# A change to a kernel

A Trainium2 kernel in raw Bass. Each change is traced through the code before it is run; then its result is given, and at the end why.

## The inputs

From the reference program:

~~~python
kernel_name = 'mk_gnn_preln_d2_gnn_r32_9a9099'
~~~

The reference program's inputs, by name, type and shape:

~~~text
x: float32 [50000, 128]
src: int32 [100000]
dst: int32 [100000]
edge_attr_64: float32 [1650000, 64]
L0_gnn_Wl1: float32 [128, 128]
L0_gnn_bl1: float32 [128]
L0_gnn_Wr1: float32 [128, 128]
L0_gnn_Wlh: float32 [2, 128, 128]
L0_gnn_blh: float32 [2, 128]
L0_gnn_Wrh: float32 [2, 128, 128]
L1_gnn_W: float32 [128, 128]
L1_gnn_att_src: float32 [128]
L1_gnn_att_dst: float32 [128]
L1_gnn_bias: float32 [128]
L1_gnn_We: float32 [64, 128]
L1_gnn_be: float32 [128]
~~~

## The kernel

This version passes the check below. Parts that the changes do not touch are left out, as marked.

~~~python
import concourse.bass as bass
from concourse import mybir
from contextlib import ExitStack
F32 = mybir.dt.float32
BF16 = mybir.dt.bfloat16
I32 = mybir.dt.int32
ALU = mybir.AluOpType
ACT = mybir.ActivationFunctionType
AX = mybir.AxisListType
P = 128
N = 50000
E = 100000
D = 128
TILE = 2 * P
NG = -(-N // TILE)
NPAD = NG * TILE
TAIL = N - (NG - 1) * TILE
BEYOND = 1 << 20
NW = 3
SG = 4
NSG = NG // SG
SW = 2 * SG + 1
WG = 8
GW = 2 * WG + 1
GROUPS = -(-NG // WG)
LAST_W = 2 * (NG - (GROUPS - 1) * WG) + 1
NWIN = (GROUPS - 1) * GW + LAST_W
GROUP_ROWS = WG // 2
RUN = 5 * P
FRONT = P
HWIN = 5
GJ = SG * TILE // P
GTAIL = N - (NSG - 1) * SG * TILE
GR = 7
GAHEAD = 5
MOVES = 8
MOVES_S = 9
HALF = NG // 2
UNROLL = 12
WRING = UNROLL // SG * SW
MRING = 2 * SW
RING = 4
DEEP = 12
GRING = UNROLL // SG
NRING = 6
OWN = 7
NT = -(-N // P)
NE = -(-E // P)
TAIL_T = N - (NT - 1) * P
NAT_P, NAT = 125, 800
CW = 132
FAR = float(1 << 18)
NOWHERE = -1000.0
BIG = 2.0 ** 126
CUT = 2.0 ** 100
LAYERS = 3
SP = 3
EP = (E // (RUN + 1) + 2) * (RUN + 1)
# ... lines 59 to 80 left out
    def at(self, d):
        return Step(self.i, self.off + d)
    def uses(self, ring):
        return self.off // ring if self.i is None else (UNROLL // ring) * self.i + self.off // ring
def steps(eng, late, body):
    for t in range(NG + late):
        body(Step(None, t))
def ahead(s, d):
    return [s.at(k) for k in range(d + 1)] if s.i is None and s.t == 0 else [s.at(d)]
def gathered(q, n):
    return sum(NW - (t % WG > 0) for t in range(q, n, DEEP))
def columns(g, w):
    if w == 0 and g.m == 0:
        return P, TILE
    if w == NW - 1 and (g.m == WG - 1 or g.last):
        return 0, P
    return 0, TILE
def part_columns(k, w):
    n = 2 * k + w
    return (P, TILE) if n == 0 else (0, P) if n == SW - 1 else (0, TILE)
def group_at(g):
    return g if g < GR else NSG - 1 if g == GR else g - 1
def wait(eng, sem, value):
    if not isinstance(value, int) or value > 0:
        eng.wait_ge(sem, value)
class Count:
    def __init__(self, sem):
        self.sem, self.base, self.per, self.i, self.n = sem, 0, 0, 0, 0
    def begin(self, per, i):
        self.per, self.i, self.n = per, i, 0
    def inc(self, instruction, by=1):
        instruction.then_inc(self.sem, by)
        self.n += by
    def now(self):
        return self.at(self.n)
    def at(self, n):
        return self.i * self.per + (self.base + n)
    def end(self, steps):
        assert self.n == self.per, (self.n, self.per)
        self.base += self.per * steps
def build(nc, x, src, dst, wl1, bl1, wr1, wlh, blh, wrh, w_gat, att_s, att_d, bias, out):
    ctx = ExitStack()
    with ctx:
        def sb(name, shape, dt=F32):
            return ctx.enter_context(nc.sbuf_tensor(name, shape, dt))
        def sem(name):
            return ctx.enter_context(nc.semaphore(name))
        tab = [nc.dram_tensor(f"tab{i}", [NPAD, D], F32).ap() for i in range(2)]
        turned = [nc.dram_tensor(f"turned{i}", [NG * P, TILE], F32).ap() for i in range(2)]
        inv_d = nc.dram_tensor("inv_d", [NG, TILE], F32).ap()
        packed = nc.dram_tensor("packed", [FRONT + NG * RUN + P], I32).ap()
        gen_h = nc.dram_tensor("gen_h", [NT * P, CW], F32).ap()
        gen_s = nc.dram_tensor("gen_s", [NT * P, CW], F32).ap()
        edges = [nc.dram_tensor(f"edges{i}", [EP], I32).ap() for i in range(2)]
        tab_c = nc.dram_tensor("tab_c", [NPAD, CW], F32).ap()
        x1_d = nc.dram_tensor("x1_d", [NPAD, D], F32).ap()
# ... lines 137 to 192 left out
        low_i = sb("low_i", [HALF, HWIN, P], I32)
        src_i = sb("src_i", [HALF, HWIN, P], I32)
        after = sb("after", [HALF, HWIN, P])
        is_tail = sb("is_tail", [HALF, 2, P], I32)
        filled = sb("filled", [HALF, HWIN, P])
        dst_f = sb("dst_f", [HALF, HWIN, P])
        src_f = sb("src_f", [HALF, HWIN, P])
        half_n = sb("half_n", [HALF, 4])
        over = sb("over", [HALF, 4])
# ... lines 202 to 212 left out
        flag = sb("flag", [1, 1], I32)
        idx = sb("idx", [P, GROUPS * GW], I32)
        dcol = sb("dcol", [P, GROUPS * GW])
        rows = sb("rows", [P, WRING, CW])
# ... lines 217 to 283 left out
        bank = [ctx.enter_context(nc.psum_tensor(f"bank{i}", [P, 512], F32)) for i in range(8)]
# ... lines 285 to 292 left out
        def pair(bk, w=D, stride=D):
            return bk[:, 0:2 * stride].rearrange("p (j w) -> p j w", j=2)[:, :, 0:w]
        names = ("const_g const_v prep_v prep_ld nat_ld src_ld nxt_ld wt_ld row_ld run_ld "
# ... lines 296 to 298 left out
                 "st3 x1_v x1b_v stx0 stx1 "
                 "one_v turn cl0 cl1 cl2 cl3 cl4 cl5 cl6 cl7 cl8 cl9 cl10 cl11 cx0 cx1 cx2 cx3 cx4 cx5 cut_v sc_a zm_done "
                 "mx_v mt_a fs_v pf_a br_done hs_v pr_a t1_v "
                 "pv_done res_v cd_v bn_v out0 out1 out2 out3 zrow flag_v flag_ps wg_cp flag_rdy "
                 "ge_v ge_a ge_m gn_v gn_a "
                 "gn_m low_g edge_st prep_seq turn_v turn_s chain_v chain_ps shift_g").split()
        S = {n: sem(n) for n in names}
# ... lines 306 to 308 left out
        S.update((n, S[of]) for n, of in zip(general, main, strict=True))
        row_ld = [sem(f"row_ld{q}") for q in range(DEEP)]
        def rows_there(eng, g, ph):
            eng.wait_ge(row_ld[g.q], 16 * ((ph - 1) * gathered(g.q, NG) + gathered(g.q, g.t + 1)))
        def own_there(eng, g, ph):
            if ph == 1:
                eng.wait_ge(S["oc_a"], g.t + 1)
            else:
                eng.wait_ge(S[f"ol{g.v}"], 16 * ((ph - 2) * (NG // OWN) + g.uses(OWN) + 1))
        block = ctx.enter_context(nc.Block())
        def pair_rows(a, t):
            return a[t * TILE:(t + 1) * TILE, :].rearrange("(p j) d -> p j d", j=2)
        def kept(ph, t, ring):
            return (ph - 1) * NG + max(t - ring + 1, 0)
        def node_rows(a, t):
            return a[bass.ds(t * TILE, TILE), :].rearrange("(j p) d -> p j d", j=2)
# ... lines 325 to 331 left out
            def load_g(g):
                n = GTAIL // GJ if group_at(g) == NSG - 1 else P
                at = group_at(g) * SG * TILE
                eng.dma_start(x_g[0:n, g % GR, :], x[at:at + n * GJ, :].rearrange("(p j) d -> p (j d)", j=GJ)
                              ).then_inc(S[f"xg{g % GR}"], 16)
# ... lines 337 to 379 left out
            def load_x(s):
                ld = S[f"x_ld{s.r}"]
                if s.last:
                    eng.dma_start(xin[0:TAIL // 2, s.r, :, :],
                                  x[N - TAIL:N, :].rearrange("(p j) d -> p j d", j=2)).then_inc(ld, 16)
                else:
                    eng.dma_start(xin[:, s.r, :, :], pair_rows(x, s.t)).then_inc(ld, 16)
# ... lines 387 to 391 left out
                def load(g):
                    if ph > 1:
                        wait(eng, S["dense_done"], kept(ph, g.t, OWN))
                        eng.dma_start(own_t[:, g.v, :], turned[(ph - 1) % 2][g.t * P:(g.t + 1) * P, :]
                                      ).then_inc(S[f"ol{g.v}"], 16)
                    wait(eng, S["t_v"], kept(ph, g.t, RING))
                    eng.dma_start(inv_b[:, g.r, :], inv_d[g.t, :].partition_broadcast(P)
                                  ).then_inc(S[f"il{g.r}"], 16)
# ... lines 400 to 446 left out
        def gpsimd_program(eng):
# ... lines 448 to 464 left out
            eng.memset(g_new[:, :], 0.0).then_inc(S["low_g"], 1)
            eng.memset(g_node[:, :], 0.0).then_inc(S["low_g"], 1)
            eng.memset(g_x[:, :], 0.0).then_inc(S["low_g"], 1)
            eng.memset(g_init[:, :, :], 0.0).then_inc(S["low_g"], 1)
            eng.wait_ge(S["low_g"], 8)
            eng.affine_select(out=low[:, :], in_=low[:, :], compare_op=ALU.is_ge, fill=1.0,
                              base=0, pattern=[[1, P]], channel_multiplier=-1).then_inc(S["low_g"], 1)
            eng.memset(g_init[:, 1, D + 1:D + 2], -BIG).then_inc(S["low_g"], 1)
            eng.memset(g_node[:, D:D + 1], 1.0).then_inc(S["low_g"], 1)
            eng.wait_ge(S["prep_v"], 1)
            for q in range(2):
                eng.indirect_dma_start(out=row_d[:, q, :], out_offset=None,
                                       in_=dst.rearrange("(p a) -> p a", a=NAT),
                                       in_offset=bass.IndirectOffsetOnAxis(ap=row_i[:, q:q + 1], axis=0)
                                       ).then_inc(S["row_ld"], 16)
            eng.wait_ge(S["prep_v"], 2)
            eng.wait_ge(S["edge_st"], 64)
            view = [a.rearrange("(p a) -> p a", a=RUN + 1) for a in edges]
            for q in range(2):
                for a, to in zip(view, (run_s, run_d)):
                    eng.indirect_dma_start(out=to[:, q, :], out_offset=None, in_=a,
                                           in_offset=bass.IndirectOffsetOnAxis(ap=start_i[:, q:q + 1], axis=1)
                                           ).then_inc(S["run_ld"], 16)
            eng.wait_ge(S["net_v"], 1)
            eng.wait_ge(S["front_d"], 32)
            eng.dma_start(packed[FRONT:FRONT + NG * RUN].rearrange("(u e) -> u e", u=HALF),
                          word[:, :, :].rearrange("u q e -> u (q e)")).then_inc(S["pk_st"], 16)
            eng.wait_ge(S["pk_st"], 16)
            blocks = packed.rearrange("(p a) -> p a", a=P)
            to = [head[:, k, :] for k in range(4)] + [tail[:, 0, :], tail[:, 1, :], head[:, 4, :]]
            for k in range(7):
                eng.indirect_dma_start(out=to[k], out_offset=None, in_=blocks,
                                       in_offset=bass.IndirectOffsetOnAxis(ap=slice_i[:, k:k + 1], axis=1)
                                       ).then_inc(S["win_ld"], 16)
            eng.wait_ge(S["flag_rdy"], 1)
            ok = eng.value_load(flag[0:1, 0:1], min_val=0, max_val=1)
            with eng.If(ok):
                fast_gpsimd(eng)
            with eng.Else():
                general_gpsimd(eng)
        def fast_gpsimd(eng):
            eng.wait_ge(S["zrow"], 1)
            eng.wait_ge(S["idx_g"], 1)
            for ph in range(1, LAYERS + 2):
                ka = (ph - 1) * NG
                if ph == 1:
                    for g in range(GR):
                        eng.wait_ge(S[f"hg{g}"], 16 * len(range(g, NSG, GR)))
                for r in range(RING):
                    wait(eng, S[f"st{r}"], 16 * ((ph - 1) * NG // RING))
                table = tab[(ph - 1) % 2] if ph <= LAYERS else tab_c
                width = D if ph <= LAYERS else CW
                def gathers(s):
                    if not s.there:
                        return
                    if ph <= LAYERS:
                        wait(eng, S["agg_done"], ka + s.t - DEEP + 1)
                    else:
                        wait(eng, S["pv_done"], s.t - DEEP + 1)
                    if s.i is not None:
                        eng.sem_inc(S["turn"], 1)
                    for w in s.new:
                        eng.indirect_dma_start(out=rows[:, s.win[w], 0:width], out_offset=None, in_=table,
                                               in_offset=bass.IndirectOffsetOnAxis(
                                                   ap=idx[:, s.w + w:s.w + w + 1], axis=0),
                                               bounds_check=NPAD - 1, oob_is_err=False
                                               ).then_inc(row_ld[s.q], 16)
                if ph == LAYERS + 1:
                    eng.wait_ge(S["agg_done"], LAYERS * NG)
                steps(eng, 0, gathers)
        def scalar_program(eng):
            def weights():
                for n in range(7):
                    eng.wait_ge(S["wt_ps"], n + 1)
                    to = wcat[:, n // 2, (n % 2) * D:(n % 2 + 1) * D] if n < 6 else w_t[:, :]
                    eng.activation(to, bank[n][:, 0:P], ACT.Copy).then_inc(S["wt_cp"], 1)
                eng.activation(wg[:, 0:D], w_raw[:, 6, :], ACT.Copy).then_inc(S["wt_cp"], 1)
                eng.wait_ge(S["wt_ps"], 8)
                eng.activation(wg[:, D:D + 2], bank[0][:, 0:2], ACT.Copy).then_inc(S["wg_cp"], 1)
            for g in range(NSG + 1):
                if g == GAHEAD:
                    weights()
                if g < NSG:
                    eng.wait_ge(S["ln_v"], g + 1)
                    eng.activation(std[:, g % 2, :], mv[:, g % 2, :, 1], ACT.Sqrt, bias=eps[:, 0:1]
                                   ).then_inc(S["ln_a"], 1)
                o = g - 1
                if o >= 0:
                    eng.wait_ge(S["nmr_v"], o + 1)
                    for j in range(GJ):
                        a = eng.activation(x_g[:, o % GR, j * D:(j + 1) * D], x_g[:, o % GR, j * D:(j + 1) * D],
                                           ACT.Relu, bias=nmr[:, o % 2, j:j + 1], scale=rstd[:, o % 2, j:j + 1])
                    a.then_inc(S["h_a"], 1)
            eng.wait_ge(S["flag_rdy"], 1)
            ok = eng.value_load(flag[0:1, 0:1], min_val=0, max_val=1)
            with eng.If(ok):
                fast_scalar(eng)
            with eng.Else():
                general_scalar(eng)
        def fast_scalar(eng):
            def norm_scale(g, k):
                eng.wait_ge(S["ln_v"], k + 1)
                eng.activation(std[:, g.b, 0:2], mv[:, g.b, 0:2, 1], ACT.Sqrt, bias=eps[:, 0:1]
                               ).then_inc(S["ln_a"], 1)
            def norm(g, k, to, tile, at):
                eng.wait_ge(S["nmr_v"], k + 1)
                for j in range(2):
                    a = eng.activation(to[:, j, :], tile[:, at, j, :], ACT.Relu,
                                       bias=nmr[:, g.b, j:j + 1], scale=rstd[:, g.b, j:j + 1])
                a.then_inc(S["h_a"], 1)
            def store_t(o, ph, done):
                eng.wait_ge(done, max(ph - 1, 0) * NG + o.t + 1)
                eng.dma_start(turned[ph % 2][o.t * P:(o.t + 1) * P, :], new_t[:, o.v, :]).then_inc(S[f"sq{o.v}"], 16)
            def store_h(o, ph, done):
                eng.wait_ge(done, max(ph - 1, 0) * NG + o.t + 1)
                eng.dma_start(pair_rows(tab[ph % 2], o.t), new_h[:, o.r, :, :]).then_inc(S[f"st{o.r}"], 16)
            for ph in range(1, LAYERS):
                ka = (ph - 1) * NG
                def phase(s):
                    for o in ahead(s, 2):
                        if ph == 1 and o.there:
                            eng.wait_ge(S["ot_done"], o.t + 1)
                            wait(eng, S["dense_done"], o.t - OWN + 1)
                            eng.activation(own_t[:, o.v, :].rearrange("p (n j) -> p j n", j=2),
                                           pair(ps_own[o.b], D, D), ACT.Copy).then_inc(S["oc_a"], 1)
                    o = s.at(-4)
                    if o.there:
                        eng.wait_ge(S["dense_done"], ka + o.t + 1)
                        wait(eng, S["tr_done"], kept(ph, o.t, OWN))
                        wait(eng, S[f"sq{o.v}"], 16 * ((ph - 1) * (NG // OWN) + o.uses(OWN)))
                        eng.activation(new_t[:, o.v, :], ps_zz[ph][o.t % len(ps_zz[ph])][:, 0:TILE], ACT.Identity,
                                       bias=b_col[:, ph - 1:ph]).then_inc(S["z_a"], 1)
                    o = s.at(-8)
                    if o.there:
                        eng.wait_ge(S["tr_done"], ka + o.t + 1)
                        wait(eng, S[f"st{o.r}"], 16 * ((ph - 1) * (NG // RING) + o.uses(RING)))
                        eng.activation(new_h[:, o.r, :, :], pair(ps_n[o.b], D, D), ACT.Copy).then_inc(S["n_cp"], 1)
                        store_t(o, ph, S["l_v"])
                    if s.at(-9).there:
                        store_h(s.at(-9), ph, S["n_cp"])
                steps(eng, 9, phase)
            ka = (LAYERS - 1) * NG
            for v in range(OWN):
                eng.wait_ge(S[f"sq{v}"], 16 * (LAYERS - 1) * (NG // OWN))
            for r in range(RING):
                eng.wait_ge(S[f"st{r}"], 16 * (LAYERS - 1) * (NG // RING))
            def phase_3(s):
                o = s.at(-4)
                if o.there:
                    eng.wait_ge(S["dense_done"], ka + o.t + 1)
                    wait(eng, S["x1_v"], o.t - 1)
                    eng.activation(act[:, o.b, :, :], pair(ps_zz[LAYERS][o.b], D, D), ACT.Copy).then_inc(S["z_a"], 1)
                if s.at(-5).there:
                    norm_scale(s.at(-5), NSG + s.t - 5)
                o = s.at(-6)
                if o.there:
                    wait(eng, S["tr_done"], ka + o.t - 1)
                    norm(o, NSG + o.t, h_c[:, o.b, :, :], x1, o.r)
                o = s.at(-8)
                if o.there:
                    eng.wait_ge(S["tr_done"], ka + o.t + 1)
                    wait(eng, S["wg_done"], o.t - 1)
                    eng.activation(h_t[:, o.b, :], ps_n[o.b][:, 0:TILE], ACT.Copy).then_inc(S["ht_cp"], 1)
                o = s.at(-10)
                if o.there:
                    eng.wait_ge(S["wg_done"], o.t + 1)
                    eng.wait_ge(S[f"st{o.r}"], 16 * ((LAYERS - 1) * (NG // RING) + o.uses(RING)))
                    eng.activation(g_c[:, o.r, :, 0:D + 2], pair(ps_g[o.b], D + 2, TILE), ACT.Copy
                                   ).then_inc(S["g_cp"], 1)
                o = s.at(-11)
                if o.there:
                    eng.wait_ge(S["g_cp"], o.t + 1)
                    eng.dma_start(pair_rows(tab_c, o.t), g_c[:, o.r, :, :]).then_inc(S[f"st{o.r}"], 16)
            eng.wait_ge(S["one_v"], 1)
            steps(eng, 11, phase_3)
            def phase_c(s):
                if s.there:
                    eng.wait_ge(S["cut_v"], s.t + 1)
                    rows_there(eng, s, LAYERS + 1)
                    wait(eng, S["zm_done"], s.t - SG - 2)
                    for w in s.new:
                        a, b = columns(s, w)
                        m = eng.activation(score[:, s.mw[w], a:b], cut[:, s.win[w], a:b], ACT.Identity,
                                           bias=rows[:, s.win[w], D:D + 1])
                    m.then_inc(S["sc_a"], 1)
                o = s.at(-1)
                if o.there:
                    eng.wait_ge(S["mx_v"], o.t + 1)
                    wait(eng, S["br_done"], o.uses(SG) - 1)
                    eng.activation(node_of[:, o.n, :], ps_z[o.t % 3][:, :], ACT.Identity, scale=1.0 / CUT,
                                   bias=ones[:, 0:1]).then_inc(S["mt_a"], 1)
                    if s.k == 0:
                        eng.wait_ge(S["fs_v"], 10 * o.uses(SG) + 5)
                        eng.activation(pself[:, :], dself[:, :], ACT.Exp).then_inc(S["pf_a"], 1)
                o = s.at(-7)
                if o.there:
                    eng.wait_ge(S["hs_v"], 4 * o.uses(SG) + 4)
                    wait(eng, S["pv_done"], o.t - SG - 2)
                    for w in o.parts:
                        a, b = part_columns(o.k, w)
                        m = eng.activation(prob[:, o.mw[w], a:b], cut[:, o.win[w], a:b], ACT.Exp,
                                           bias=ed[:, o.g, 2 * o.k + w:2 * o.k + w + 1])
                    m.then_inc(S["pr_a"], 1)
            for b in range(2):
                eng.wait_ge(S[f"stx{b}"], 16 * (NG // 2))
            steps(eng, 7, phase_c)
        def tensor_program(eng):
            eng.wait_ge(S["const_g"], 4)
            eng.wait_ge(S["prep_ld"], 1)
            eng.transpose(bank[7][:, 0:NAT_P], first[:, :], ident[0:NAT_P, 0:NAT_P]).then_inc(S["first_ps"], 1)
            eng.wait_ge(S["wt_ld"], 16 * 15)
            for n in range(7):
                eng.transpose(bank[n][:, 0:P], w_raw[:, n, :], ident[:, :]).then_inc(S["wt_ps"], 1)
            eng.wait_ge(S["wt_cp"], 8)
            eng.matmul(bank[0][:, 0:2], w_t[:, :], att[:, :], start=True, stop=True).then_inc(S["wt_ps"], 1)
            eng.wait_ge(S["shift_g"], GROUP_ROWS)
            eng.wait_ge(S["chain_v"], 1)
            for k in range(1, GROUP_ROWS):
                m = eng.matmul(bank[1][0:HALF, 3 * k:3 * k + 3], shift_m[:, k - 1, :], carry[:, :], start=True, stop=True)
            m.then_inc(S["chain_ps"], 1)
            eng.wait_ge(S["flag_v"], 1)
            eng.matmul(bank[1][0:1, 0:8], ones[:, 0:1], stat[:, :], start=True, stop=True).then_inc(S["flag_ps"], 1)
            eng.wait_ge(S["end_v"], 1)
            for to, of in ((bank[2], src_f), (bank[3], dst_f)):
                for k in range(HWIN):
                    m = eng.transpose(to[:, k * HALF:(k + 1) * HALF], of[:, k, :], ident[0:HALF, 0:HALF])
            m.then_inc(S["ix_ps"], 1)
            eng.wait_ge(S["flag_rdy"], 1)
            ok = eng.value_load(flag[0:1, 0:1], min_val=0, max_val=1)
            with eng.If(ok):
                fast_tensor(eng)
            with eng.Else():
                general_tensor(eng)
        def fast_tensor(eng):
            eng.wait_ge(S["wg_cp"], 1)
            eng.wait_ge(S["idx_g"], 2)
            def sums(s, ph):
                eng.wait_ge(S["mask_done"], (ph - 1) * NG + s.t + 1)
                wait(eng, S["sum_v"], kept(ph, s.t, len(ps_agg[ph])))
                rows_there(eng, s, ph)
                to = ps_agg[ph][s.t % len(ps_agg[ph])]
                for w, a, b in ((1, 0, TILE), (0, 0, P), (2, P, TILE)):
                    c = a if w == 1 else P - a
                    m = eng.matmul(to[:, a:b], rows[:, s.win[w], 0:D], mask[:, s.mw[w], c:c + b - a],
                                   start=(w == 1), stop=(w == 2))
                m.then_inc(S["agg_done"], 1)
            for ph in range(1, LAYERS):
                ka = (ph - 1) * NG
                def phase(s):
                    for o in ahead(s, 3):
                        if ph == 1 and o.there:
                            eng.wait_ge(S[f"x_ld{o.r}"], 16 * (o.uses(RING) + 1))
# ... lines 717 to 723 left out
                    if o.there:
# ... lines 725 to 727 left out
                        to = ps_zz[ph][o.t % len(ps_zz[ph])][:, 0:TILE]
                        eng.matmul(to, wcat[:, ph - 1, D:2 * D], own_t[:, o.v, :], start=True, stop=False)
                        eng.matmul(to, wcat[:, ph - 1, 0:D], agg_t[:, o.r, :], start=False, stop=True
                                   ).then_inc(S["dense_done"], 1)
                    o = s.at(-7)
                    if o.there:
                        eng.wait_ge(S["l_v"], ka + o.t + 1)
                        wait(eng, S["n_cp"], kept(ph, o.t, 2))
                        for j in range(2):
                            m = eng.transpose(ps_n[o.b][:, j * P:(j + 1) * P],
                                              new_t[:, o.v, :].rearrange("p (n j) -> p j n", j=2)[:, j, :],
                                              ident[:, :])
                        m.then_inc(S["tr_done"], 1)
                steps(eng, 7, phase)
                if ph == 1:
                    eng.wait_ge(S["oc_a"], NG)
                    eng.wait_ge(S["sum_v"], NG)
                    eng.wait_ge(S["z_a"], NG)
            ka = (LAYERS - 1) * NG
            eng.wait_ge(S["sum_v"], ka)
            eng.wait_ge(S["z_a"], ka)
            eng.wait_ge(S["n_cp"], ka)
            eng.wait_ge(S["b_v"], 1)
            def phase_3(s):
                if s.there:
                    sums(s, LAYERS)
                o = s.at(-3)
                if o.there:
                    own_there(eng, o, LAYERS)
                    eng.wait_ge(S["t_v"], ka + o.t + 1)
                    eng.wait_ge(S["z_a"], kept(LAYERS, o.t, 2))
                    to = ps_zz[LAYERS][o.b]
                    eng.matmul(to[:, 0:TILE], ones_b[0:SP, :], b_row[:, :, :].rearrange("p j d -> p (j d)"),
                               start=True, stop=False)
                    for j in range(2):
                        of_j = to[:, j * D:(j + 1) * D]
                        eng.matmul(of_j, own_t[:, o.v, :].rearrange("p (n j) -> p j n", j=2)[:, j, :],
                                   wcat[:, LAYERS - 1, D:2 * D], start=False, stop=False)
                        m = eng.matmul(of_j, agg_t[:, o.r, :].rearrange("p (n j) -> p j n", j=2)[:, j, :],
                                       wcat[:, LAYERS - 1, 0:D], start=False, stop=(j == 1))
                    m.then_inc(S["dense_done"], 1)
                o = s.at(-7)
                if o.there:
                    eng.wait_ge(S["h_a"], NSG + o.t + 1)
                    wait(eng, S["ht_cp"], o.t - 1)
                    for j in range(2):
                        m = eng.transpose(ps_n[o.b][:, j * P:(j + 1) * P], h_c[:, o.b, j, :], ident[:, :])
                    m.then_inc(S["tr_done"], 1)
                o = s.at(-9)
                if o.there:
                    eng.wait_ge(S["ht_cp"], o.t + 1)
                    wait(eng, S["g_cp"], o.t - 1)
                    for j in range(2):
                        m = eng.matmul(ps_g[o.b][:, j * TILE:j * TILE + D + 2], h_t[:, o.b, j * P:(j + 1) * P],
                                       wg[:, :], start=True, stop=True)
                    m.then_inc(S["wg_done"], 1)
            steps(eng, 9, phase_3)
            eng.wait_ge(S["g_cp"], NG)
            eng.wait_ge(S["sum_v"], LAYERS * NG)
            eng.wait_ge(S["ht_cp"], NG)
            eng.wait_ge(S["z_a"], LAYERS * NG)
            def phase_c(s):
                if s.there:
                    eng.wait_ge(S["sc_a"], s.t + 1)
                    wait(eng, S["mt_a"], s.t - 2)
                    for j in range(2):
                        for n in range(2):
                            m = eng.transpose(ps_z[s.t % 3][:, j * TILE + n * P:j * TILE + (n + 1) * P],
                                              score[:, s.mw[j + n], (1 - n) * P:(2 - n) * P], ident[:, :])
                    m.then_inc(S["zm_done"], 1)
                o = s.at(-8)
                if o.there:
                    eng.wait_ge(S["pr_a"], o.t + 1)
                    wait(eng, S["res_v"], o.t - SG + 1)
                    for j in range(2):
                        for n in range(2):
                            m = eng.matmul(ps_o[o.k][:, j * TILE:j * TILE + D + 3],
                                           prob[:, o.mw[j + n], (1 - n) * P:(2 - n) * P],
                                           rows[:, o.win[j + n], 0:D + 3], start=(n == 0), stop=(n == 1))
                    m.then_inc(S["pv_done"], 1)
                o = s.at(-1)
                if o.there and s.k == 0:
                    eng.wait_ge(S["mt_a"], o.t + 1)
                    eng.wait_ge(S["fs_v"], 10 * o.uses(SG) + 10)
                    wait(eng, S["hs_v"], 4 * o.uses(SG))
                    for w in range(SW):
                        for h in (w - 1, w):
                            if 0 <= h < 2 * SG:
                                f = o.at(h // 2 - SG + 1)
                                at = (h % 2) * TILE + (w - h) * P
                                m = eng.matmul(ps_e[:, 6 * w:6 * w + 6], node_of[:, f.n, at:at + P],
                                               adm_b[:, h, :, :].rearrange("p v k -> p (v k)"),
                                               start=(h == max(w - 1, 0)), stop=(h == min(w, 2 * SG - 1)))
                    m.then_inc(S["br_done"], 1)
            steps(eng, 8, phase_c)
        def vector_program(eng):
            eng.memset(pad[:, :], BEYOND)
            eng.memset(d_nxt[:, :], N).then_inc(S["const_v"], 1)
            eng.memset(ones[:, :], 1.0).then_inc(S["const_v"], 1)
            eng.memset(eps[:, :], 1e-5).then_inc(S["const_v"], 1)
            eng.memset(stat[:, :], 0.0).then_inc(S["const_v"], 1)
            eng.memset(ones_b[:, :], 1.0).then_inc(S["const_v"], 1)
            eng.wait_ge(S["const_g"], 4)
            seq = [0]
            def op(ins):
                seq[0] += 1
                ins.then_inc(S["prep_seq"], 1)
                eng.wait_ge(S["prep_seq"], seq[0])
            op(eng.tensor_copy(part[:, :], part_i[:, :]))
            op(eng.tensor_scalar(thr[:, 0:1], part[:, 0:1], 2.0 * TILE, None, ALU.mult))
            op(eng.tensor_scalar(thr[:, 1:2], part[:, 0:1], 2.0 * TILE, float(TILE), ALU.mult, ALU.add))
            eng.wait_ge(S["nat_ld"], 16)
            op(eng.tensor_scalar(first[:, :], ones[0:NAT_P, :], d_nat[:, 0:1], None, ALU.mult))
            eng.sem_inc(S["prep_ld"], 1)
            op(eng.tensor_copy(iota[:, :], iota_i[:, :]))
            op(eng.tensor_scalar(iota_b[:, :], iota[:, 0:TILE], 0.0, None, ALU.add))
            op(eng.tensor_scalar(nth_i[:, :], part_i[0:HALF, 0:1], GROUP_ROWS - 1, None, ALU.bitwise_and))
            op(eng.tensor_copy(later[:, 0:1], nth_i[:, :]))
            for k in range(1, GROUP_ROWS):
                op(eng.tensor_scalar(later[:, k:k + 1], later[:, 0:1], float(k), None, ALU.is_ge))
            op(eng.memset(zero4[:, :], 0.0))
            op(eng.memset(lead[:, :], 0.0))
            op(eng.memset(n7[:, :], 0.0))
            for k, at in enumerate((0, 0, RUN, RUN, -RUN, 0, RUN)):
                op(eng.tensor_scalar(base7[:, k:k + 1], part[0:HALF, 0:1], 2.0 * RUN, float(FRONT + at),
                                     ALU.mult, ALU.add))
            eng.wait_ge(S["first_ps"], 1)
            for q in range(2):
                op(eng.tensor_scalar(cmp_n[0:HALF, 0:NAT_P], bank[7][0:HALF, 0:NAT_P], thr[0:HALF, q:q + 1], None,
                                     ALU.is_lt))
# ... lines 858 to 861 left out
            def stats_g(g):
                eng.wait_ge(S[f"xg{g % GR}"], 16 * (g // GR + 1))
                wait(eng, S["ln_v"], g)
                for j in range(GJ):
                    m = eng.bn_stats(bst[:, j, :], x_g[:, g % GR, j * D:(j + 1) * D])
                m.then_inc(S["bn_v"], 1)
                wait(eng, S["ln_a"], g - 1)
                eng.wait_ge(S["bn_v"], g + 1)
                for j in range(GJ):
                    m = eng.bn_aggr(mv[:, g % 2, j, :], bst[:, j, :])
                m.then_inc(S["ln_v"], 1)
            def scale_g(g):
                eng.wait_ge(S["ln_a"], g + 1)
                wait(eng, S["h_a"], g - 1)
                eng.reciprocal(rstd[:, g % 2, :], std[:, g % 2, :]).then_inc(S["rs_v"], 1)
                eng.wait_ge(S["rs_v"], g + 1)
                eng.scalar_tensor_tensor(nmr[:, g % 2, :], mv[:, g % 2, :, 0], -1.0, rstd[:, g % 2, :], ALU.mult,
                                         ALU.mult).then_inc(S["nmr_v"], 1)
            def groups(a, b):
                for g in range(a, b):
                    stats_g(g)
                    if g:
                        scale_g(g - 1)
# ... lines 885 to 915 left out
            op(eng.tensor_tensor_scan(lead[:, 1:5], over[:, :], zero4[:, :], 0.0, ALU.add, ALU.max))
            op(eng.tensor_copy(carry[:, 0:1], lead[:, 4:5]))
            op(eng.tensor_reduce(carry[:, 1:2], over[:, :], AX.X, ALU.add))
            op(eng.tensor_copy(carry[:, 2:3], stat[0:HALF, 4:5]))
            eng.sem_inc(S["chain_v"], 1)
            groups(8, 10)
            op(eng.scalar_tensor_tensor(w_a[:, :, :], run_s[:, :, 0:RUN], float(TILE), drel[:, :, :],
                                        ALU.mult, ALU.add))
            op(eng.tensor_tensor(word[:, :, :], w_a[:, :, :], valid[:, :, :], ALU.mult))
            eng.wait_ge(S["chain_ps"], 1)
            op(eng.tensor_copy(prev[:, :], bank[1][0:HALF, 3:12]))
            op(eng.tensor_tensor(came[:, 0:1], prev[:, 6:7], later[:, 3:4], ALU.mult))
            for k in (2, 1):
                to = came[:, 0:1] if k > 1 else lead[:, 0:1]
                op(eng.tensor_tensor(came[:, 1:2], prev[:, 3 * k - 2:3 * k - 1], came[:, 0:1], ALU.add))
                op(eng.tensor_tensor(came[:, 1:2], came[:, 1:2], prev[:, 3 * k - 3:3 * k - 2], ALU.max))
                op(eng.tensor_tensor(to, came[:, 1:2], later[:, k:k + 1], ALU.mult))
            op(eng.tensor_copy(n7[:, 4:5], prev[:, 2:3]))
            op(eng.tensor_tensor_scan(lead[:, 1:5], over[:, :], zero4[:, :], lead[:, 0:1], ALU.add, ALU.max))
            op(eng.tensor_copy(n7[:, 1:4:2], half_n[:, 0:4:2]))
            op(eng.tensor_copy(n7[:, 5:7], stat[0:HALF, 3:5]))
            op(eng.tensor_copy(off7[:, 0:4], lead[:, 0:4]))
            op(eng.tensor_copy(off7[:, 4:7], lead[:, 0:5:2]))
            op(eng.tensor_tensor(slice_f[:, :], base7[:, :], n7[:, :], ALU.add))
            op(eng.tensor_tensor(slice_f[:, :], slice_f[:, :], off7[:, :], ALU.subtract))
            op(eng.tensor_scalar(slice_i[:, :], slice_f[:, :], 0.0, None, ALU.max))
            op(eng.tensor_scalar(over5[:, :], lead[:, :], float(P), None, ALU.is_gt))
            op(eng.tensor_reduce(stat[0:HALF, 5:6], over5[:, :], AX.X, ALU.add))
            eng.sem_inc(S["flag_v"], 1)
            groups(10, 12)
            op(eng.tensor_copy(fill5[:, :], lead[:, :]))
            op(eng.tensor_tensor(fill5[:, 0:4], lead[:, 0:4], half_n[:, :], ALU.add))
            def close_up(w, b):
                k = 1 << b
                op(eng.tensor_scalar(bit[:, :, 0:RUN - k], w[:, :, k:RUN], k, None, ALU.bitwise_and))
                op(eng.copy_predicated(w[:, :, 0:RUN - k], bit[:, :, 0:RUN - k], w[:, :, k:RUN]))
            for b in range(MOVES):
                close_up(word, b)
                if b < MOVES - 1:
                    groups(12 + b, 13 + b)
            eng.sem_inc(S["net_v"], 1)
            eng.wait_ge(S["flag_ps"], 1)
            op(eng.tensor_copy(stat_sb[:, :], bank[1][0:1, 0:8]))
            op(eng.tensor_tensor(flag_f[:, 0:1], stat_sb[:, 0:1], stat_sb[:, 2:3], ALU.add))
            op(eng.tensor_tensor(flag_f[:, 0:1], flag_f[:, 0:1], stat_sb[:, 5:6], ALU.add))
            op(eng.tensor_scalar(flag_f[:, 0:1], flag_f[:, 0:1], 0.0, None, ALU.is_equal))
            op(eng.tensor_scalar(flag_f[:, 1:2], stat_sb[:, 1:2], float(N), None, ALU.is_equal))
            op(eng.tensor_tensor(flag_f[:, 2:3], stat_sb[:, 3:4], stat_sb[:, 4:5], ALU.add))
            op(eng.tensor_scalar(flag_f[:, 2:3], flag_f[:, 2:3], float(E - N), None, ALU.is_equal))
            op(eng.tensor_tensor(flag_f[:, 0:1], flag_f[:, 0:1], flag_f[:, 1:2], ALU.mult))
            op(eng.tensor_tensor(flag[:, :], flag_f[:, 0:1], flag_f[:, 2:3], ALU.mult))
            groups(19, 25)
            off_k = lead[:, :].unsqueeze(2).to_broadcast([HALF, HWIN, P])
            fill_k = fill5[:, :].unsqueeze(2).to_broadcast([HALF, HWIN, P])
            at_k = iota[0:HALF, 0:P].unsqueeze(1).to_broadcast([HALF, HWIN, P])
            op(eng.tensor_tensor(after[:, :, :], at_k, off_k, ALU.is_ge))
            op(eng.tensor_tensor(filled[:, :, :], at_k, fill_k, ALU.is_lt))
            op(eng.tensor_scalar(is_tail[:, :, :], after[:, 0:4:2, :], 0.0, None, ALU.is_equal))
            eng.wait_ge(S["win_ld"], 16 * 7)
            op(eng.copy_predicated(head[:, 0:4:2, :], is_tail[:, :, :], tail[:, :, :]))
            op(eng.tensor_scalar(low_i[:, :, :], head[:, :, :], P - 1, None, ALU.bitwise_and))
            op(eng.tensor_scalar(src_i[:, :, :], head[:, :, :], 8, None, ALU.logical_shift_right))
            op(eng.scalar_tensor_tensor(dst_f[:, :, :], after[:, :, :], float(P), low_i[:, :, :], ALU.mult, ALU.add))
            op(eng.scalar_tensor_tensor(dst_f[:, :, :], dst_f[:, :, :], 1.0, filled[:, :, :], ALU.add, ALU.mult))
            op(eng.tensor_scalar(src_f[:, :, :], filled[:, :, :], -FAR, FAR, ALU.mult, ALU.add))
            op(eng.tensor_tensor(src_f[:, :, :], src_f[:, :, :], src_i[:, :, :], ALU.add))
            eng.sem_inc(S["end_v"], 1)
            groups(25, 29)
            eng.wait_ge(S["ix_ps"], 1)
            for to, frm, less in ((idx, bank[2], 0.0), (dcol, bank[3], -1.0)):
                view = to[:, :].rearrange("p (g w) -> p g w", w=GW)
                by = frm[:, 0:HWIN * HALF].rearrange("p (k u) -> p u k", k=HWIN)
                for o in range(GROUP_ROWS):
                    n = len(range(o, HALF, GROUP_ROWS))
                    op(eng.tensor_scalar(view[:, 0:n, 4 * o:4 * o + 4], by[:, o:HALF:GROUP_ROWS, 0:4], less, None,
                                         ALU.add))
                op(eng.tensor_scalar(view[:, 0:n, GW - 1], by[:, GROUP_ROWS - 1:HALF:GROUP_ROWS, HWIN - 1], less, None,
                                     ALU.add))
                op(eng.tensor_scalar(to[:, NWIN - 1:NWIN], by[:, HALF - 1, HWIN - 1:HWIN], less, None, ALU.add))
                eng.sem_inc(S["idx_g"], 1)
            groups(29, NSG)
            scale_g(NSG - 1)
            eng.sem_inc(S["flag_rdy"], 1)
            ok = eng.value_load(flag[0:1, 0:1], min_val=0, max_val=1)
            eng.wait_ge(S["wt_ld"], 16 * 15)
            with eng.If(ok):
                fast_vector(eng, op, close_up)
            with eng.Else():
                general_vector(eng)
        def fast_vector(eng, op, close_up):
            eng.wait_ge(S["low_g"], 11)
            def stats(g, k, tile, at):
                wait(eng, S["ln_v"], k)
                for j in range(2):
                    m = eng.bn_stats(bst[:, j, :], tile[:, at, j, :])
                m.then_inc(S["bn_v"], 1)
            def stats_end(g, k):
                eng.wait_ge(S["bn_v"], k + 1)
                if g.i is not None:
                    eng.sem_inc(S["turn_v"], 1)
                for j in range(2):
                    m = eng.bn_aggr(mv[:, g.b, j, :], bst[:, j, :])
                m.then_inc(S["ln_v"], 1)
            def scale(g, k):
                eng.wait_ge(S["ln_a"], k + 1)
                wait(eng, S["h_a"], k - 1)
                eng.reciprocal(rstd[:, g.b, 0:2], std[:, g.b, 0:2]).then_inc(S["rs_v"], 1)
            def shift(g, k):
                eng.wait_ge(S["rs_v"], k + 1)
                eng.scalar_tensor_tensor(nmr[:, g.b, 0:2], mv[:, g.b, 0:2, 0], -1.0, rstd[:, g.b, 0:2], ALU.mult,
                                         ALU.mult).then_inc(S["nmr_v"], 1)
            op(eng.tensor_tensor(in_tile[:, :, :], in_tile[:, :, :], valid[:, :, :], ALU.subtract))
            op(eng.tensor_tensor(w_a[:, :, :], iota[0:HALF, :].unsqueeze(1).to_broadcast([HALF, 2, RUN]),
                                 drel[:, :, :], ALU.subtract))
            op(eng.tensor_tensor(ends[:, :, :], w_a[:, :, :], in_tile[:, :, :], ALU.mult))
            for b in range(MOVES_S):
                close_up(ends, b)
            op(eng.tensor_copy(deg[:, :, 0:1], ends[:, :, 0:1]))
            op(eng.tensor_tensor(deg[:, :, 1:TILE], ends[:, :, 1:TILE], ends[:, :, 0:TILE - 1], ALU.subtract))
            op(eng.tensor_scalar(deg[:, :, :], deg[:, :, :], 1.0, 1.0, ALU.add, ALU.max))
            op(eng.reciprocal(deg[:, :, :], deg[:, :, :]))
            eng.sem_inc(S["deg_v"], 1)
            def masks(g, to, io, done, w, value):
                if w not in g.new:
                    return
                a, b = columns(g, w)
                node = dcol[:, bass.ds(g.w + w, 1)]
                if value is None:
                    m = eng.tensor_scalar(to[:, g.mw[w], a:b], io[:, a:b], node, None, ALU.is_equal)
                else:
                    m = eng.tensor_scalar(to[:, g.win[w], a:b], io[:, a:b], node, value, ALU.not_equal, ALU.mult)
                if w == NW - 1:
                    m.then_inc(S[done], 1)
            def mask_part(g, ph, w):
                if g.there:
                    if w == 0:
                        wait(eng, S["agg_done"], kept(ph, g.t, 8))
                    masks(g, mask, iota, "mask_done", w, None)
            def with_own(o, ph):
                ka = (ph - 1) * NG
                eng.wait_ge(S["agg_done"], ka + o.t + 1)
                own_there(eng, o, ph)
                wait(eng, S["dense_done"], kept(ph, o.t, RING))
                ps = ps_agg[ph][o.t % len(ps_agg[ph])]
                eng.tensor_tensor(agg_t[:, o.r, :], ps[:, 0:TILE], own_t[:, o.v, :], ALU.add).then_inc(S["sum_v"], 1)
            def mean(o, ph):
                eng.wait_ge(S["sum_v"], (ph - 1) * NG + o.t + 1)
                eng.wait_ge(S[f"il{o.r}"], 16 * ((ph - 1) * (NG // RING) + o.uses(RING) + 1))
                eng.tensor_tensor(agg_t[:, o.r, :], agg_t[:, o.r, :], inv_b[:, o.r, :], ALU.mult
                                  ).then_inc(S["t_v"], 1)
            def leaky(at):
                eng.scalar_tensor_tensor(at, at, 0.01, at, ALU.mult, ALU.max).then_inc(S["l_v"], 1)
# ... lines 1068 to 1140 left out
            def phase_c(s):
                def cut_part(g, w):
                    if g.there:
                        if w == 0:
                            wait(eng, S["pr_a"], g.t - DEEP + 1)
                        masks(g, cut, iota_b, "cut_v", w, -CUT)
# ... lines 1147 to 1152 left out
                if front:
# ... lines 1154 to 1160 left out
                    wait(eng, S["br_done"], o.uses(SG))
                    eng.wait_ge(S["mx_v"], o.t + 1)
                    eng.tensor_tensor(top[:, :], mx[:, :], oc[:, :, D], ALU.max).then_inc(fs, 1)
                    wait(eng, S["pf_a"], o.uses(SG))
# ... lines 1165 to 1224 left out
                if s.there:
                    eng.wait_ge(S["zm_done"], s.t + 1)
                    eng.tensor_reduce(mx[:, 2 * s.k:2 * s.k + 2], ps_z[s.t % 3][:, :].rearrange("p (j e) -> p j e", j=2),
                                      AX.X, ALU.max).then_inc(S["mx_v"], 1)
                if back:
                    eng.wait_ge(hs, at + 1)
# ... lines 1231 to 1253 left out
        NODE_V, NODE_M, NODE_A = (4, 5, 5, 12, 12), (0, 2, 2, 4, 0), (2, 1, 1, 4, 1)
        def tile_of(a, t, w=None):
            rows_ = a[bass.ds(t * P, P), :] if not isinstance(t, int) else a[t * P:(t + 1) * P, :]
            return rows_ if w is None else rows_[:, 0:w]
        def node_loop(eng, body):
            with eng.Fori(0, NT - 1) as t:
                body(t, P)
            body(NT - 1, TAIL_T)
# ... lines 1262 to 1299 left out
        def general_gpsimd(eng):
            stored = {0: 32, 1: 32, 2: 32, 3: 48}
            v_base = 0
            for ph in range(LAYERS + 1):
# ... lines 1304 to 1308 left out
                with eng.Fori(0, NE) as i:
# ... lines 1310 to 1317 left out
                    for to, frm, c in ((g_row, table, 0), (g_sum, gen_s, 1), (g_dst, table, 1))[:k]:
                        rw.inc(eng.indirect_dma_start(out=to[:, :], out_offset=None, in_=frm,
                                                      in_offset=bass.IndirectOffsetOnAxis(ap=se[:, c:c + 1], axis=0),
                                                      bounds_check=N - 1, oob_is_err=False), 16)
                    eng.wait_ge(S["ge_v"], i * v_n + (v_base + v_n))
                    eng.sem_inc(S["turn"], 1)
                    st.inc(eng.indirect_dma_start(out=gen_s,
                                                   out_offset=bass.IndirectOffsetOnAxis(ap=w_idx[:, :], axis=0),
                                                  in_=g_new[:, :], in_offset=None,
                                                  bounds_check=N - 1, oob_is_err=False), 16)
                    eng.wait_ge(S[f"ge_st{ph}"], st.now())
                    eng.sem_inc(S["turn"], 1)
# ... lines 1330 to 1346 left out
                    def a(ins):
                        ins.then_inc(S["gn_a"], 1)
                    def v_at(n):
                        eng.wait_ge(S["gn_v"], t * vn + (v_base + n))
                    def m_at(n):
                        eng.wait_ge(S["gn_m"], t * mn + (m_base + n))
# ... lines 1353 to 1373 left out
        def general_tensor(eng):
            v_base = a_base = 0
            for ph in range(LAYERS + 2):
# ... lines 1377 to 1399 left out
                def body(t, n):
                    if ph in (1, 2, 3):
# ... lines 1402 to 1404 left out
                        eng.wait_ge(S["gn_a"], t * an + (a_base + 1))
                        eng.matmul(bank[1][:, 0:D], g_t[:, 0:P], wcat[:, ph - 1, 0:D], start=True, stop=False)
                        eng.matmul(bank[1][:, 0:D], g_t[:, P:2 * P], wcat[:, ph - 1, D:2 * D], start=False, stop=True
                                   ).then_inc(S["gn_m"], 1)
                    if ph == 3:
# ... lines 1410 to 1418 left out
        def general_vector(eng):
# ... lines 1420 to 1422 left out
            def edge_ids(o, i, kb):
                eng.wait_ge(S[f"ge_ld{kb // NE}"], i * 32 + 32)
                o(eng.tensor_copy(df[:, :], se[:, 1:2]))
                o(eng.tensor_scalar(wide[:, :], ones[:, :], df[:, 0:1], None, ALU.mult))
            def first_of(o):
                o(eng.tensor_tensor(tmp[:, :], same[:, :], low[:, :], ALU.mult))
                o(eng.tensor_reduce(g1[:, 0:1], tmp[:, :], AX.X, ALU.max))
                o(eng.tensor_scalar(g1[:, 1:2], g1[:, 0:1], FAR, None, ALU.mult))
                o(eng.tensor_tensor(w_idx[:, :], g1[:, 1:2], df[:, :], ALU.add))
            def sums(ph):
# ... lines 1433 to 1435 left out
                    def o(ins):
                        ev.inc(ins)
                        eng.wait_ge(S["ge_v"], ev.now())
# ... lines 1439 to 1450 left out
                    def o(ins):
                        ev.inc(ins)
                        eng.wait_ge(S["ge_v"], ev.now())
# ... lines 1454 to 1486 left out
                    def o(ins):
                        nv.inc(ins)
                        eng.wait_ge(S["gn_v"], nv.now())
                    def stats_of(tile):
                        o(eng.bn_stats(g_st[:, :], tile))
                        if n == P:
                            eng.sem_inc(S["turn_v"], 1)
                        o(eng.bn_aggr(g_mv[:, :], g_st[:, :]))
                    def scale_of(a_at):
                        eng.wait_ge(S["gn_a"], t * an + (a_base + a_at))
                        o(eng.reciprocal(g1[:, 1:2], g1[:, 0:1]))
                        o(eng.scalar_tensor_tensor(g1[:, 2:3], g_mv[:, 0:1], -1.0, g1[:, 1:2], ALU.mult, ALU.mult))
# ... lines 1499 to 1541 left out
_INS = ['x', 'src', 'dst', 'L0_gnn_Wl1', 'L0_gnn_bl1', 'L0_gnn_Wr1', 'L0_gnn_Wlh', 'L0_gnn_blh', 'L0_gnn_Wrh',
        'L1_gnn_W', 'L1_gnn_att_src', 'L1_gnn_att_dst', 'L1_gnn_bias']
def kernel(**inputs):
# ... lines 1545 to 1547 left out
    from concourse.bass_utils import run_bass_kernel_spmd as _run
    nc = _bacc.Bacc("TRN2", target_bir_lowering=False, num_devices=1)
    arrays, args = {}, []
    for name in _INS:
        a = _np.ascontiguousarray(inputs[name])
        arrays[f"in_{name}"] = a
        args.append(nc.dram_tensor(f"in_{name}", a.shape, _mybir.dt.from_np(a.dtype), kind="ExternalInput").ap())
    args.append(nc.dram_tensor("out_0", (N, D), _mybir.dt.float32, kind="ExternalOutput").ap())
# ... lines 1556 to 1558 left out
~~~

## The check

Each version is built for the chip and then run in the instruction-level simulator with its race detector on. The run must end, and the outputs must be finite and agree with the reference within bounds. A version can fail by a data race, a semaphore race, a deadlock, NaN or inf, wrong values, a read of memory that it has not written, or a refusal by the build. The simulator fills memory that was never written with NaN and refuses most reads of bytes that still belong to an earlier tile.

## Change 1, to the kernel above

~~~diff
--- before.py
+++ after.py
@@ -649,7 +649,7 @@
                     m.then_inc(S["sc_a"], 1)
                 o = s.at(-1)
                 if o.there:
-                    eng.wait_ge(S["mx_v"], o.t + 1)
+                    eng.wait_ge(S["zm_done"], o.t + 1)
                     wait(eng, S["br_done"], o.uses(SG) - 1)
                     eng.activation(node_of[:, o.n, :], ps_z[o.t % 3][:, :], ACT.Identity, scale=1.0 / CUT,
                                    bias=ones[:, 0:1]).then_inc(S["mt_a"], 1)
@@ -790,6 +790,7 @@
                 if s.there:
                     eng.wait_ge(S["sc_a"], s.t + 1)
                     wait(eng, S["mt_a"], s.t - 2)
+                    wait(eng, S["mx_v"], s.t - 2)
                     for j in range(2):
                         for n in range(2):
                             m = eng.transpose(ps_z[s.t % 3][:, j * TILE + n * P:j * TILE + (n + 1) * P],
~~~

### Trace

1. Hunk 1 (`fast_scalar`, `phase_c`, `o = s.at(-1)`): the wait ahead of the activation that reads `ps_z[o.t % 3]` and writes `node_of[:, o.n, :]` changes from `mx_v >= o.t + 1` to `zm_done >= o.t + 1`. Hunk 2 (`fast_tensor`, `phase_c`): a wait `mx_v >= s.t - 2` is added before the transposes into `ps_z[s.t % 3]`. No shape or index changes.

2. Writers and readers of `ps_z`. TensorE writes it with four transposes, and the last does `m.then_inc(S["zm_done"], 1)`. VectorE reads it in `eng.tensor_reduce(mx[:, 2 * s.k:2 * s.k + 2], ps_z[s.t % 3][:, :]...)` after `zm_done >= s.t + 1`, and increments `mx_v`. ScalarE reads it in the activation that increments `mt_a`. The column range is j * 256 + n * 128 up to 512 fp32, which is 2 KiB, one whole bank over all 128 partitions. Both readers take the entire bank.

3. Is the data there for ScalarE? Tile 0: `zm_done >= 1` is met by the last transpose of tile 0. Tile 100: 101. Tile 195 (NG = 196): 196. The increment sits on the producing matmul-type instruction, and MATMULs complete in program order, so the read after write closes.

4. May TensorE overwrite too early? Tile 3 uses slot 0, held by tile 0: `mt_a >= 1` and `mx_v >= 1`. Tile 100 reuses the slot of tile 97: both counts need 98. Tile 195 reuses the slot of tile 192: both need 193. For tiles 0 to 2 the values are at most 0 and `wait` skips them. The new wait covers the VectorE reader that `mt_a` no longer implies. This closes.

5. Can the added wait form a cycle? At tile 3 TensorE needs `mx_v >= 1`, whose reduce needs `zm_done >= 1`, already issued. The old chain through `mt_a` needed the same reduce. The new chain is no stronger, so no deadlock arises. The only printed increment of `mx_v` is on that VectorE reduce, one per tile, and it is never cleared in the printed code.

6. Does another consumer rely on `mt_a` implying `mx_v`? The `br_done` matmul reads `node_of` and `adm_b`, guarded by `mt_a` and `fs_v`. VectorE's `top` waits for `mx_v` itself. No printed consumer loses its guard.

7. Are the two readers still ordered with each other? Before, ScalarE started only after the reduce finished. Now the reduce and the activation of tile t are both released by `zm_done >= t + 1`. They are on different engines and read the same bank and all quadrants. The Trainium skill's PSUM page states that two engines on one bank × quadrant at once raise `PSUM_COLLISION`, reads against reads and ScalarE against VectorE included, and that the readers can get wrong data; the bank must be guarded by semaphore.

8. Could an indirect wait restore the order? In a middle trip, s.t = 101 and o.t = 100, ScalarE has passed `cut_v >= 102`. Had VectorE issued the last cut of tile 101 after the reduce of tile 100, that might order the pair. The placement of `cut_part` is left out, so this is undecided.

9. The last tile settles it. At s.t = 196, `s.there` is false, so the `cut_v` block is skipped. For o.t = 195, ScalarE waits for `zm_done >= 196` and for `br_done` at `o.uses(SG) - 1`, which concerns an earlier group. Earlier `pr_a` work at o = s.at(-7) waits for `hs_v` of earlier tiles, at most tile 188. `fs_v` is waited for only after the activation. VectorE cannot have done tile 195's reduce before `zm_done` reaches 196, and nothing ScalarE waits for follows that reduce. In the other direction, the printed wait on the reduce is only `zm_done`; `pf_a` for this group comes later. At least this pair has no order.

10. Does time keep them apart? Both start from the same increment and stream 512 elements per partition, so overlap is likely. Values could still be unchanged in a simulator that treats reads as harmless, which is the remaining uncertainty.

11. Weighing: data arrival, slot reuse and progress all close. The first fault met is the unordered ScalarE and VectorE access to one `ps_z` bank, certain at tile 195 and possible from tile 0. The forecast is a PSUM bank conflict, reported as a race.

Verdict before the run: it fails with a data race (chance of passing: 27 in 100).

### Result

The version failed with a data race.

~~~text
PsumBankConflict: PSUM bank conflict (core 0): Activation READ(bank0) and the earlier DVE READ(bank0) both use PSUM bank 0, partitions 0-31, and nothing orders them: the earlier instruction is DVE instruction #5643 and engine Activation is only synchronized with DVE instructions through #5640.
Prior Instruction I-49179 : DVE TensorReduce wait:S[zm_done]>=1 out=[dt.float32@mx_set:[[8, 128], [1, 2]]] in=[dt.float32@bank0_set:[[512, 128], [256, 2], [1, 256]]] op=AluOpType.max axis=AxisListType.X  update:S[mx_v]++1
Current Instruction I-19637 : ACT Activation wait:S[zm_done]>=1 out=[dt.bfloat16@sage_set+9216:[[17920, 128], [1, 512]]] in=[dt.float32@bank0_set:[[512, 128], [1, 512]], dt.float32@ones_set:[[128, 128], [1, 1]], 0.0000000000000000000000000000007888609052210118, 0] func=ActivationFunctionType.Identity  update:S[mt_a]++1
~~~

## Why change 1 failed

Another version passed the same check. Against the failing version:

~~~diff
--- before.py
+++ after.py
@@ -526,8 +526,7 @@
                     for w in s.new:
                         eng.indirect_dma_start(out=rows[:, s.win[w], 0:width], out_offset=None, in_=table,
                                                in_offset=bass.IndirectOffsetOnAxis(
-                                                   ap=idx[:, s.w + w:s.w + w + 1], axis=0),
-                                               bounds_check=NPAD - 1, oob_is_err=False
+                                                   ap=idx[:, s.w + w:s.w + w + 1], axis=0)
                                                ).then_inc(row_ld[s.q], 16)
                 if ph == LAYERS + 1:
                     eng.wait_ge(S["agg_done"], LAYERS * NG)
@@ -649,7 +648,7 @@
                     m.then_inc(S["sc_a"], 1)
                 o = s.at(-1)
                 if o.there:
-                    eng.wait_ge(S["zm_done"], o.t + 1)
+                    eng.wait_ge(S["mx_v"], o.t + 1)
                     wait(eng, S["br_done"], o.uses(SG) - 1)
                     eng.activation(node_of[:, o.n, :], ps_z[o.t % 3][:, :], ACT.Identity, scale=1.0 / CUT,
                                    bias=ones[:, 0:1]).then_inc(S["mt_a"], 1)
@@ -790,7 +789,6 @@
                 if s.there:
                     eng.wait_ge(S["sc_a"], s.t + 1)
                     wait(eng, S["mt_a"], s.t - 2)
-                    wait(eng, S["mx_v"], s.t - 2)
                     for j in range(2):
                         for n in range(2):
                             m = eng.transpose(ps_z[s.t % 3][:, j * TILE + n * P:j * TILE + (n + 1) * P],
@@ -978,8 +976,7 @@
             op(eng.tensor_scalar(src_i[:, :, :], head[:, :, :], 8, None, ALU.logical_shift_right))
             op(eng.scalar_tensor_tensor(dst_f[:, :, :], after[:, :, :], float(P), low_i[:, :, :], ALU.mult, ALU.add))
             op(eng.scalar_tensor_tensor(dst_f[:, :, :], dst_f[:, :, :], 1.0, filled[:, :, :], ALU.add, ALU.mult))
-            op(eng.tensor_scalar(src_f[:, :, :], filled[:, :, :], -FAR, FAR, ALU.mult, ALU.add))
-            op(eng.tensor_tensor(src_f[:, :, :], src_f[:, :, :], src_i[:, :, :], ALU.add))
+            op(eng.tensor_tensor(src_f[:, :, :], filled[:, :, :], src_i[:, :, :], ALU.mult))
             eng.sem_inc(S["end_v"], 1)
             groups(25, 29)
             eng.wait_ge(S["ix_ps"], 1)
~~~

`ps_z[o.t % 3]` fills one PSUM bank, and both VectorE's `tensor_reduce` and ScalarE's activation read all of it. In the failing version both wait only for the transposes: each instruction in the message shows `wait:S[zm_done]>=1`, which is tile 0 in bank0. The reduce gives `update:S[mx_v]++1`, but ScalarE no longer waits for it. The message states that ScalarE is synchronized with DVE only through #5640, while the reduce is #5643. Two engines therefore hold bank 0, partitions 0-31, with no order between them.

The added `wait(eng, S["mx_v"], s.t - 2)` on TensorE protects the next overwrite of the slot, from tile 3 on. It does not order the two readers.

The repair puts `eng.wait_ge(S["mx_v"], o.t + 1)` back before the activation, so the reduce of a tile completes first. That cures the fault. The TensorE wait can then go, since `mt_a` again implies the reduce. The other two differences, the dropped `bounds_check` and the new `src_f` line, touch neither `ps_z` nor a wait between its readers.

The deciding rule is in the Trainium skill's PSUM page: two engines on one bank and quadrant at once collide, reads against reads included, with error 1004 and mostly wrong data for the readers. The message applies the same rule. A chip would be harmed when the two reads overlap, which is likely as one increment releases both; not run there.

The trace in hindsight. The forecast was right. Step 7 decided it: both readers of a tile are released by `zm_done >= t + 1` on one bank. Step 9 claims more than the printed code shows. Its `hs_v` wait for tile 188 asks for 4 * 47 + 4 = 192, the count of the whole group of tiles 188 to 191, and VectorE prints `if back:` with `eng.wait_ge(hs, at + 1)` after the reduce of the same trip. The definition of `back` and the rest of that work are left out, so whether part of that count follows the reduce of tile 195 is open. "Nothing ScalarE waits for follows that reduce", and "certain at tile 195" in step 11, are therefore unproven. The other steps hold. The slot counts recompute: 3 - 2 = 1, 100 - 2 = 98, 195 - 2 = 193, and NG is 196. Step 8 met the left-out placement of `cut_part`, and step 9 tried to go round it with tile 195, without closing the `hs_v` path; in the direction from ScalarE to VectorE it speaks of the printed wait alone. The message names tile 0, so the result settles step 8's doubt for that tile: the unseen lines give no order there. It also settles step 10's doubt whether the simulator treats two reads as harmless; it refuses them.

To carry over. When a wait on one reader's semaphore is replaced by a wait on the producer's, check whether the two readers are on different engines and share a PSUM bank and quadrant. Guarding the later overwrite does not order the readers.
